# Earlier column loading and retuned SBUF buffer counts in the windowed GNN kernel

A Trainium2 kernel in Tile, reviewed for correctness before it was run.

## The reference

~~~python
import numpy as np
import jax
import jax.numpy as jnp
def _softmax(x, axis=-1):
    return jax.nn.softmax(x, axis=axis)
def _gelu(x):
    return jax.nn.gelu(x, approximate=True)
def _silu(x):
    return jax.nn.silu(x)
def _sigmoid(x):
    return jax.nn.sigmoid(x)
def _layernorm(x, axis=-1, eps=1e-05):
    m = jnp.mean(x, axis=axis, keepdims=True)
    v = jnp.var(x, axis=axis, keepdims=True)
    return (x - m) / jnp.sqrt(v + eps)
def _scatter_add(tgt, idx, src, axis=0):
    return tgt.at[idx].add(src)
def _segment_sum(src, seg, n):
    return jax.ops.segment_sum(src, seg, n)
kernel_name = 'mk_gnn_preln_d1_gnn_r8_57709c'
def setup_inputs(seed: int=0):
    np.random.seed(seed)
    _w = jnp.asarray
    def _rec_inputs():
        import jax
        import jax.numpy as jnp
        _gk = jax.random.key(seed)
        x = -0.0003713 + 1 * jax.random.normal(jax.random.fold_in(_gk, 1), (12500, 128), jnp.float32)
        src = jax.random.randint(jax.random.fold_in(_gk, 2), (200000,), 0, 12500, jnp.int32)
        dst = jax.random.randint(jax.random.fold_in(_gk, 3), (200000,), 0, 12500, jnp.int32)
        _o = jnp.argsort(dst, stable=True)
        src = src[_o]
        dst = dst[_o]
        return (x, src, dst)
    x, src, dst = _rec_inputs()
    def _L0_gnn_setup():
        import jax, jax.numpy as jnp
        import numpy as np
        N, E, D, H = (12500, 75000, 128, 512)
        key = jax.random.key(seed)
        ks = jax.random.split(key, 9)
        s = 0.05
        return {'z': jax.random.normal(ks[0], (N, D), dtype=jnp.float32), 'edge_index': jax.random.randint(ks[1], (2, E), 0, N, dtype=jnp.int64), 'Wg': jax.random.normal(ks[2], (D, D), dtype=jnp.float32) * s, 'Ws': jax.random.normal(ks[3], (D, D), dtype=jnp.float32) * s, 'bg': jnp.zeros((D,), dtype=jnp.float32), 'W1': jax.random.normal(ks[4], (D, H), dtype=jnp.float32) * s, 'b1': jnp.zeros((H,), dtype=jnp.float32), 'W2': jax.random.normal(ks[5], (H, H), dtype=jnp.float32) * s, 'b2': jnp.zeros((H,), dtype=jnp.float32), 'W3': jax.random.normal(ks[6], (H, D), dtype=jnp.float32) * s, 'b3': jnp.zeros((D,), dtype=jnp.float32)}
    _L0_gnn_all = _L0_gnn_setup()
    _L0_gnn_in = {k: v for k, v in _L0_gnn_all.items() if k in ('Wg', 'Ws', 'bg', 'W1', 'b1', 'W2', 'b2', 'W3', 'b3')}
    del _L0_gnn_all
    return {'x': x, 'src': src, 'dst': dst, 'L0_gnn_Wg': _L0_gnn_in['Wg'], 'L0_gnn_Ws': _L0_gnn_in['Ws'], 'L0_gnn_bg': _L0_gnn_in['bg'], 'L0_gnn_W1': _L0_gnn_in['W1'], 'L0_gnn_b1': _L0_gnn_in['b1'], 'L0_gnn_W2': _L0_gnn_in['W2'], 'L0_gnn_b2': _L0_gnn_in['b2'], 'L0_gnn_W3': _L0_gnn_in['W3'], 'L0_gnn_b3': _L0_gnn_in['b3']}
def reference(x, src, dst, L0_gnn_Wg, L0_gnn_Ws, L0_gnn_bg, L0_gnn_W1, L0_gnn_b1, L0_gnn_W2, L0_gnn_b2, L0_gnn_W3, L0_gnn_b3):
    import jax
    import jax.numpy as jnp
    def _L0_gnn_ref(z, edge_index, Wg, Ws, bg, W1, b1, W2, b2, W3, b3):
        import jax, jax.numpy as jnp
        import numpy as np
        N, E, D, H = (12500, 75000, 128, 512)
        src, dst = (edge_index[0], edge_index[1])
        n = z.shape[0]
        msgs = z[src]
        agg = jax.ops.segment_sum(msgs, dst, num_segments=n)
        deg = jax.ops.segment_sum(jnp.ones((src.shape[0],), z.dtype), dst, num_segments=n)
        agg = agg / jnp.maximum(deg, 1.0)[:, None]
        h = jax.nn.relu(agg @ Wg + z @ Ws + bg)
        h = jnp.tanh(h @ W1 + b1)
        h = jnp.tanh(h @ W2 + b2)
        return h @ W3 + b3
    edge_index = jnp.stack([src, dst])
    h = jnp.maximum(_layernorm(x, axis=-1), 0.0)
    x = x + _L0_gnn_ref(h, edge_index, L0_gnn_Wg, L0_gnn_Ws, L0_gnn_bg, L0_gnn_W1, L0_gnn_b1, L0_gnn_W2, L0_gnn_b2, L0_gnn_W3, L0_gnn_b3)
    return x
_drawn_inputs = setup_inputs
def setup_inputs(seed=0):
    import zlib
    import numpy as np
    out = dict(_drawn_inputs(seed))
    spreads = {'L0_gnn_bg': (0.0, 0.1),
     'L0_gnn_b1': (0.0, 0.1),
     'L0_gnn_b2': (0.0, 0.1),
     'L0_gnn_b3': (0.0, 0.1)}
    factors = {}
    for name, (base, spread) in spreads.items():
        noise = np.random.default_rng([zlib.crc32(name.encode()), seed]).standard_normal(out[name].shape)
        drawn = base * np.exp(spread * noise) if base else spread * noise
        out[name] = jnp.asarray(drawn.astype(out[name].dtype))
    for name, factor in factors.items():
        out[name] = (out[name] * factor).astype(out[name].dtype)
    return out
~~~

## The kernel before

This version passed the check below.

Parts that the change does not touch are left out, as marked.

~~~python
from contextlib import ExitStack
import concourse.bass as bass
import concourse.tile as tile
from concourse import mybir
from concourse._compat import with_exitstack
F32 = mybir.dt.float32
BF16 = mybir.dt.bfloat16
I32 = mybir.dt.int32
U8 = mybir.dt.uint8
AF = mybir.ActivationFunctionType
ALU = mybir.AluOpType
AX = mybir.AxisListType
PSUM = bass.MemoryType.PSUM
P = 128
EPS = 1e-5
CPR = 16
BLK = 512
PIECE = 10
GRP = 8
NRAW = 10
RAW0 = 256
STEP = 112
AHEAD = 26
LATE, SOON = 28, 14
LEAD = 24
QUICK = 1312
SPREAD = 8
BEHIND = 2
EVERY = 4
AT = 3
SHARES = 64, 104
FROM, ENDS = 80, (1480, 1540)
MARGIN = 18
TOGETHER = 4
LOADS = 16
TAB_AT = 17728
WINDOWS = ((0, 144), (1496, 88), (1536, 56), (1552, 40))
W_RAW = 160
W = 24
W_MAX = max(W_RAW, *(w for _, w in WINDOWS))
TILE_EVERY = 14
PAST = 255
MAY_BE_OFF = 240
SEEN = 656
TOLD = 14
EARLY, WINDOW_BUFS = 5, 7
NCOPY = 4
GPIECE = 16
GAHEAD = 3
def windowed(ctx, tc, x, src, dst, Wg, Ws, bg, W1, b1, W2, b2, W3, b3, out, flag):
    nc = tc.nc
    N, D = x.shape
    (E,) = src.shape
    H = W1.shape[1]
    HM = H // P
    NT = -(-N // P)
    NP = NT * P
    ROW = CPR * P
    NROW = -(-E // ROW)
    FULL = E // ROW
    REST = E - FULL * ROW
    NCH = -(-E // P)
    LAST = E - (NCH - 1) * P
    NCOL = NROW * CPR
    RAW1 = RAW0 + NRAW * STEP
    per = N * P // E
    assert D == P and H % P == 0 and per * E == N * P and RAW0 % GRP == STEP % GRP == 0
    assert all(c % GRP == 0 for c, _ in WINDOWS) and RAW1 <= WINDOWS[1][0]
    def raw(c):
        return RAW0 <= c < RAW1 and (c - RAW0) % STEP < GRP
    def first(w, span=per):
        return (span - w) // 2
    def window(c):
        if raw(c):
            return per * (c - c % GRP) + first(W_RAW, per * GRP), W_RAW
        w = [w for c0, w in WINDOWS if c0 <= c][-1]
        return per * c + first(w), w
    each = E // N
    spans = [(first(W_RAW, per * GRP) - per * GRP, W_RAW + per * GRP), *((first(w) - per, w + per) for _, w in WINDOWS)]
    off = max(max(-f, f + w) for f, w in spans)
    ahead_of = P + MAY_BE_OFF
    past_end = P * (each + 1) + SEEN
    pad_dst = 2 * N // (PAST + 1) * (PAST + 1) + PAST
    assert each * N == E and pad_dst >= 2 * N - PAST and 0 < NT * P - N < P
    under, over = off + -(-ahead_of // each), off + -(-(SEEN - MAY_BE_OFF) // each)
    assert off + max(under, over) <= PAST
    assert all(under <= n <= N - over or n % (PAST + 1) != PAST for n in range(N))
    lanes = ([], [])
    slots = [c for c in range(AT, NCH, EVERY) if FROM <= c < max(ENDS) and not raw(c)]
    within = [sum(c < end for c in slots) for end in ENDS]
    owed = [0.5] * 3
    for c in slots:
        shares = [n / k * (c < end) for n, k, end in zip(SHARES, within, ENDS)]
        owed = [o + n for o, n in zip(owed, [*shares, 1 - sum(shares)])]
        kind = max(range(3), key=lambda k: owed[k])
        owed[kind] -= 1
        if kind < 2:
            lanes[kind].append(c)
    apart = sum(lanes, [])
    blocks, n = [], 0
    for w in [BLK] * (N // BLK - 1) + [BLK // 2] + [P] * 2 + [P - 16]:
        blocks.append((n, w))
        n += w
    blocks.append((n, N - n))
    assert 0 < N - n <= P
    dram = ctx.enter_context(tc.tile_pool(name="dram", bufs=1, space=bass.MemoryType.DRAM))
    const = ctx.enter_context(tc.tile_pool(name="const", bufs=1))
    raws = ctx.enter_context(tc.tile_pool(name="raws", bufs=1))
    rows_in = ctx.enter_context(tc.tile_pool(name="rows_in", bufs=AHEAD))
    ps_c = ctx.enter_context(tc.tile_pool(name="ps_c", bufs=1, space=PSUM))
    ps_a = ctx.enter_context(tc.tile_pool(name="ps_a", bufs=2, space=PSUM))
    ps_m = ctx.enter_context(tc.tile_pool(name="ps_m", bufs=4, space=PSUM))
    ps_b = ctx.enter_context(tc.tile_pool(name="ps_b", bufs=1, space=PSUM))
    rsrc = const.tile([P, NRAW, GRP], I32, name="rsrc")
    rdst = const.tile([P, NRAW, GRP], I32, name="rdst")
    for t, a in ((rsrc, src), (rdst, dst)):
        a = a[RAW0 * P : RAW1 * P].rearrange("(u e) -> u e", u=NRAW)[:, : GRP * P]
        for u0, u1 in ((0, 1), (1, NRAW)):
            nc.sync.dma_start(t[:, u0:u1], a[u0:u1].rearrange("u (p k) -> p u k", p=P))
    setup = tc.tile_pool(name="setup", bufs=1)
    sp = setup.__enter__()
    jp = sp.tile([P, P], I32, name="jp")
    nc.gpsimd.iota(jp, pattern=[[1, P]], base=0, channel_multiplier=-1)
    lane_i = sp.tile([P, W_MAX], I32, name="lane_i")
    nc.gpsimd.iota(lane_i, pattern=[[1, W_MAX]], base=0, channel_multiplier=0)
    chunk_i = sp.tile([NROW, CPR], I32, name="chunk_i")
    nc.gpsimd.iota(chunk_i, pattern=[[1, CPR]], base=0, channel_multiplier=CPR)
    raw_i = sp.tile([P, NRAW], I32, name="raw_i")
    nc.gpsimd.iota(raw_i, pattern=[[per * STEP, NRAW]], base=window(RAW0)[0], channel_multiplier=0)
    raw_rows = []
    for g in range(NRAW):
        t = raws.tile([P, GRP, D], F32, name=f"raw{g}")
        for j in range(GRP):
            nc.gpsimd.indirect_dma_start(
                out=t[:, j, :], out_offset=None, in_=x,
                in_offset=bass.IndirectOffsetOnAxis(ap=rsrc[:, g, j : j + 1], axis=0),
            )
        raw_rows.append(t)
    ident = const.tile([P, P], F32, name="ident")
    nc.vector.tensor_scalar(ident, jp, 0.0, None, op0=ALU.is_equal)
    eps = const.tile([P, 1], F32, name="eps")
    nc.vector.memset(eps, EPS)
    shared = ps_c.tile([P, BLK], F32, name="shared")
    lane = shared[:, :W_MAX]
    stats_raw = shared[:, BLK - 2 * NRAW * GRP :].rearrange("p (s c) -> p s c", s=2)
    assert W_MAX + 2 * NRAW * GRP <= BLK
    nc.vector.tensor_copy(lane, lane_i)
    def flat(t):
        return t.rearrange("p a b -> p (a b)")
    htab = dram.tile([NP, D], F32, name="htab")
    bytes_at = dram.tile([ahead_of + NROW * ROW + past_end], U8, name="bytes_at")
    tab = const.tile([P, NP], F32, name="tab")
    scol = const.tile([P, NCOL], I32, name="scol")
    places = const.tile([NROW, CPR // EVERY, P], I32, name="places")
    dloc = const.tile([P, NCOL], F32, name="dloc")
    partner = const.tile([P, NROW, CPR // EVERY], F32, name="partner")
    OHS = 5
    oh_bufs = [const.tile([P, GRP, W], F32, name=f"oh{i}") for i in range(OHS)]
    near = const.tile([P, NRAW, GRP], F32, name="near")
    degs = const.tile([P, NT], F32, name="degs")
    found = const.tile([P, NT], F32, name="found")
    firsts = const.tile([NROW, CPR], F32, name="firsts")
    bases = const.tile([NROW, CPR], I32, name="bases")
    zeros = const.tile([P, P], BF16, name="zeros")
    nc.vector.memset(zeros, 0.0)
    begins = const.tile([1, NT], I32, name="begins")
    parity = const.tile([P, 2], F32, name="parity")
# ... lines 168 to 171 left out
    def centre(pool, xt, k, stats, bufs=2):
        nc.vector.tensor_reduce(stats[:, 0], xt, AX.X, ALU.add)
        nc.vector.scalar_tensor_tensor(xt, spread(stats[:, 0], k), -1.0 / D, xt, op0=ALU.mult, op1=ALU.add)
        sq = (pool.tile([P, PIECE, D], F32, name="sq") if bufs > 1 else pool.tile([P, GRP, W_RAW], F32, name="ohr", bufs=1)[:, :, :D])[:, :k]
# ... lines 176 to 185 left out
    with tc.tile_pool(name="ln", bufs=2) as ln:
        def indices(name, a, pad, keep):
            r = sp.tile([NROW, ROW], I32, name="idx_raw")
# ... lines 189 to 200 left out
            else:
                r8 = sp.tile([NROW, ROW], U8, name="r8")
# ... lines 203 to 205 left out
                past = sp.tile([1, max(ahead_of, past_end)], U8, name="past")
# ... lines 207 to 209 left out
            rf = sp.tile([NROW, ROW], F32, name="idx_f")
            nc.vector.tensor_copy(rf, r)
            if name == "dst":
                by_chunk = rf.rearrange("r (q p) -> r q p", p=P)
                nc.vector.tensor_copy(firsts, by_chunk[:, :, 0])
                base = sp.tile([NROW, CPR], F32, name="base")
# ... lines 216 to 221 left out
            for q0 in range(0, CPR, 4):
                p = ps_m.tile([P, 4, P], F32, name="pm")
# ... lines 224 to 226 left out
            if name == "dst":
                firsts_of = sp.tile([NROW, CPR // EVERY, P], F32, name="firsts_of")
                nc.vector.memset(firsts_of[:, :, : P // 2], -1.0)
                nc.vector.tensor_copy(firsts_of[:, :, P // 2 :], by_chunk[:, AT::EVERY, : P // 2])
                p = ps_m.tile([P, 4, P], F32, name="pm")
                for q in range(CPR // EVERY):
                    nc.tensor.transpose(p[:, q, :NROW], firsts_of[:, q, :], ident[:NROW, :NROW])
                nc.vector.tensor_copy(partner, p[:, : CPR // EVERY, :NROW].rearrange("p q r -> p r q"))
        def by_row(t):
            return t.rearrange("p (r q) -> p r q", q=CPR)
        def keep_src(q0, p):
            nc.vector.tensor_copy(by_row(scol)[:, :, q0 : q0 + 4], p)
        def keep_dst(q0, p):
            nc.vector.tensor_copy(by_row(dloc)[:, :, q0 : q0 + 4], p)
        pieces = [(0, 4), (4, PIECE - 4)] + [(t, min(PIECE, NT - t)) for t in range(PIECE, NT, PIECE)]
        for i, (t0, k) in enumerate(pieces):
            xt = ln.tile([P, PIECE, D], F32, name="xt", bufs=3)
            whole = min(N - t0 * P, k * P) // P
            rest = min(N - t0 * P, k * P) - whole * P
            if rest:
                nc.vector.memset(xt[:, whole, :], 0.0)
            nc.sync.dma_start(xt[:, :whole, :], x[t0 * P : (t0 + whole) * P, :].rearrange("(t p) d -> p t d", p=P))
            if rest:
                nc.sync.dma_start(xt[:rest, whole, :], x[(t0 + whole) * P : N, :])
            if i == 1:
                indices("src", src, 0, keep_src)
            stats = ps_a.tile([P, BLK], F32, name="agg")[:, : 2 * k].rearrange("p (s t) -> p s t", s=2)
            xt = xt[:, :k]
            centre(ln, xt, k, stats)
            factors(stats)
            h = ln.tile([P, PIECE, D], F32, name="h", bufs=2)
            scale(h[:, :k], xt, k, stats)
            nc.sync.dma_start(htab[t0 * P : (t0 + k) * P, :].rearrange("(t p) d -> p t d", p=P), h[:, :k])
        number = sp.tile([NROW, CPR], F32, name="number")
        nc.vector.tensor_copy(number, chunk_i)
        lo, hi, more = (sp.tile([NROW, CPR], F32, name=n) for n in ("lo", "hi", "more"))
        w0 = WINDOWS[0][1]
        for t, off in ((lo, first(w0)), (hi, first(w0) + w0 - W)):
            nc.vector.tensor_scalar(t, number, float(per), float(off), op0=ALU.mult, op1=ALU.add)
        for (_, w0), (c0, w) in zip(WINDOWS, WINDOWS[1:]):
            for t, off in ((lo, first(w) - first(w0)), (hi, first(w) + w - first(w0) - w0)):
                nc.vector.tensor_scalar(more, number, float(c0), float(off), op0=ALU.is_ge, op1=ALU.mult)
                nc.vector.tensor_tensor(t, t, more, op=ALU.add)
        nc.vector.tensor_scalar(lo, lo, 0.0, None, op0=ALU.max)
        nc.vector.tensor_scalar(hi, hi, float(N - W), None, op0=ALU.min)
        indices("dst", dst, pad_dst, keep_dst)
        steps = dloc[:, RAW0:RAW1].rearrange("p (u k) -> p u k", k=STEP)
        nc.vector.tensor_copy(near, steps[:, :, :GRP])
        nc.vector.tensor_tensor(
            steps[:, :, :GRP], rdst, raw_i[:, :, None].to_broadcast([P, NRAW, GRP]), op=ALU.subtract
        )
    setup.__exit__(None, None, None)
    wg = const.tile([P, D], F32, name="wg")
    nc.scalar.dma_start(wg, Wg)
    ws = const.tile([P, D], F32, name="ws")
    nc.scalar.dma_start(ws, Ws)
    w1 = const.tile([P, H], F32, name="w1")
    nc.scalar.dma_start(w1, W1)
    w2 = const.tile([P, HM, H], F32, name="w2")
    nc.scalar.dma_start(w2, W2.rearrange("(k p) f -> p k f", p=P))
    w3 = const.tile([P, HM, D], F32, name="w3")
    nc.scalar.dma_start(w3, W3.rearrange("(k p) f -> p k f", p=P))
    bgc = const.tile([P, 1], F32, name="bgc")
    nc.scalar.dma_start(bgc, bg.rearrange("(p o) -> p o", o=1))
    b1c = const.tile([P, HM], F32, name="b1c")
    b2c = const.tile([P, HM], F32, name="b2c")
    for m in range(HM):
        nc.scalar.dma_start(b1c[:, m : m + 1], b1[m * P : (m + 1) * P].rearrange("(p o) -> p o", o=1))
        nc.scalar.dma_start(b2c[:, m : m + 1], b2[m * P : (m + 1) * P].rearrange("(p o) -> p o", o=1))
    b3c = const.tile([P, 1], F32, name="b3c")
    nc.scalar.dma_start(b3c, b3.rearrange("(p o) -> p o", o=1))
    first_only = const.tile([P, 2], F32, name="first_only")
    nc.vector.memset(first_only[:, :1], -1.0)
    nc.vector.memset(first_only[:, 1:], 0.0)
    both_first = const.tile([P, 2], F32, name="both_first")
    nc.vector.memset(both_first[:, :1], 1.0)
    nc.vector.memset(both_first[:, 1:], 0.0)
    ident_ones = const.tile([P, 1], F32, name="ident_ones")
    nc.vector.memset(ident_ones, 1.0)
    ed = ctx.enter_context(tc.tile_pool(name="ed", bufs=3))
    ml = ctx.enter_context(tc.tile_pool(name="ml", bufs=2))
    rows_t, ohs, acc = {}, {}, {}
    class pe:
        def matmul(*a, **k):
            tc.keep_in_program_order(nc.tensor.matmul(*a, **k))
        def transpose(*a, **k):
            tc.keep_in_program_order(nc.tensor.transpose(*a, **k))
    def sp_dma(*a):
        tc.keep_in_program_order(nc.sync.dma_start(*a))
    def gather(c):
        r = rows_in.tile([P, D], F32, name="rows")
        nc.gpsimd.indirect_dma_start(
            out=r, out_offset=None, in_=htab,
            in_offset=bass.IndirectOffsetOnAxis(ap=scol[:, c : c + 1], axis=0),
        )
        rows_t[c] = r
    def offsets(lane, c, p0):
        r, q = divmod(c, CPR)
        kind = (mybir.EngineType.Activation, mybir.EngineType.DVE)[lane]
        loads, vs = nc.values_load_multi_w_load_instructions(
            places[r : r + 1, q // EVERY, p0 : p0 + LOADS], engines=[kind], min_val=TAB_AT,
            max_val=TAB_AT + (N - 1) * 4,
            skip_runtime_bounds_check_because="src holds rows of x, as the indirect DMAs take it to",
        )
        for ld in loads:
            if lane and last:
                tc.add_manual_dep(
                    ld.ins, last[0].ins.name,
                    mybir.DependencyInfo(mybir.DependencyClass.NoSync, mybir.DependencyReason.DATA), reason="issue_after",
                )
            tc.keep_in_program_order(ld)
        vs = [v.with_bounds(min_val=TAB_AT, max_val=TAB_AT + (N - 1) * 4, guaranteed_mod_val=0, out_of_modulus=4) for v in vs]
        return enumerate(vs, p0)
    columns, last = {}, []
    def two(lane, c, p0):
        by_pair = columns[c].rearrange("p (t i) -> p i t", t=2)
        at_v = dict(offsets(lane, c, p0))
        for p in range(p0, p0 + LOADS, 2):
            a, b = (tab[:, bass.ds((at_v[q] - TAB_AT) // 4, 1)] for q in (p, p + 1))
            yield p, by_pair[:, p // 2], a, b
    def column_copies():
        for c in lanes[0]:
            columns[c] = ed.tile([P, P], F32, name="cols1", bufs=3)
            for p0 in range(0, P, LOADS):
                for p, to, a, b in two(0, c, p0):
                    act.activation(to, both_first, AF.Identity, bias=b, scale=a)
                    if (p + 2) % TOGETHER == 0:
                        yield
    def column_pairs():
        for c in lanes[1]:
            columns[c] = ed.tile([P, P], F32, name="cols2", bufs=4)
            for p0 in range(0, P, LOADS):
                for p, to, a, b in two(1, c, p0):
                    last[:] = [tc.keep_in_program_order(nc.vector.scalar_tensor_tensor(
                        to, first_only, a, b.to_broadcast([P, 2]), op0=ALU.mult, op1=ALU.subtract
                    ))]
                yield
    def turn(c):
        pt, both = ps_m.tile([P, 4, P], F32, name="pm"), columns.pop(c)
        pe.transpose(pt[:, 0, :], both, ident)
        r = ed.tile([P, D], F32, name="turned", bufs=4)
        act.activation(r, pt[:, 0, :], AF.Copy, scale=-1.0 if c in lanes[0] else 1.0)
        rows_t[c] = r
    class act:
        def activation(*a, **k):
            tc.keep_in_program_order(nc.scalar.activation(*a, **k))
        def copy(*a):
            tc.keep_in_program_order(nc.scalar.copy(*a))
    def raw_stats(i):
        return stats_raw[:, :, i * GRP : (i + 1) * GRP]
    def raw_scaled(i):
        h = raw_rows[i]
        scale(h, h, GRP, raw_stats(i))
        for j in range(GRP):
            rows_t[RAW0 + i * STEP + j] = h[:, j]
    nearby, newest = {}, []
    def onehot(g):
        k = min(GRP, NCH - g * GRP)
        is_raw = raw(g * GRP)
        w = W_RAW if is_raw else W
        oh = ed.tile([P, GRP, W_RAW], F32, name="ohr", bufs=1) if is_raw else oh_bufs[g % OHS]
        newest[:] = [nc.vector.tensor_tensor(
            oh[:, :k, :w], lane[:, None, :w].to_broadcast([P, k, w]),
            dloc[:, g * GRP : g * GRP + k][:, :, None].to_broadcast([P, k, w]), op=ALU.is_equal,
        )]
        for c in range(g * GRP, g * GRP + k):
            if c in lanes[0] or c in lanes[1]:
                r, q = divmod(c, CPR)
                nc.vector.scalar_tensor_tensor(
                    oh[:, c % GRP, :W], lane[:, :W], partner[:, r, q // EVERY : q // EVERY + 1], oh[:, c % GRP, :W],
                    op0=ALU.is_equal, op1=ALU.subtract,
                )
        ohs[g] = oh
    def told_begins():
        less = flat(ed.tile([P, GRP, W_RAW], F32, name="ohr", bufs=1)).bitcast(U8)
        less = less[:NROW, : NT * CPR].rearrange("r (t q) -> r t q", q=CPR)
        nc.vector.scalar_tensor_tensor(
            less, firsts[:, None, :].to_broadcast([NROW, NT, CPR]), 1.0 / P,
            lane[:NROW, :NT, None].to_broadcast([NROW, NT, CPR]), op0=ALU.mult, op1=ALU.is_lt,
        )
        many = degs[:NROW, :]
        nc.vector.tensor_reduce(many, less, AX.X, ALU.add)
        p = flat(ps_m.tile([P, 4, P], F32, name="pm"))
        pe.matmul(p[:1, :NT], ident_ones[:NROW], many, start=True, stop=True)
        nc.vector.tensor_scalar(begins, p[:1, :NT], float(P), float(ahead_of - P - MAY_BE_OFF), op0=ALU.mult, op1=ALU.add)
    told = {}
    def seen(t):
        if t % TOLD == 0:
            u = min(t + TOLD, NT)
            loads, vs = nc.values_load_multi_w_load_instructions(
                begins[:1, t:u], engines=[mybir.EngineType.SP], min_val=0, max_val=NCH * P,
                skip_runtime_bounds_check_because="a count of chunks is at most the number of chunks",
            )
            for ld in loads:
                tc.keep_in_program_order(ld)
            told.update(enumerate(vs, t))
        w = ed.tile([P, SEEN], U8, name="nearby", bufs=WINDOW_BUFS)
        at_v = bytes_at[bass.ds(told.pop(t), (P - 1) * each + SEEN)]
        sp_dma(w, bass.AP(tensor=at_v.tensor, offset=at_v.offset, ap=[[each, P], [1, SEEN]]))
        nearby[t] = w
    def tallied(t):
        w = nearby.pop(t)
        done = nc.vector.tensor_scalar(
            w, w, parity[:, t % 2 : t % 2 + 1], None, op0=ALU.is_equal, op1=ALU.add, accum_out=found[:, t : t + 1]
        )
        if newest:
            tc.add_manual_dep(
                done.ins, newest[0].ins.name,
                mybir.DependencyInfo(mybir.DependencyClass.NoSync, mybir.DependencyReason.DATA), reason="issue_after",
            )
        if t % 4 == 3 or t == NT - 1:
            some = slice(t // 4 * 4, t + 1)
            nc.vector.tensor_scalar(degs[:, some], found[:, some], 1.0, None, op0=ALU.max)
            nc.vector.reciprocal(degs[:, some], degs[:, some])
    def checked():
        u = dloc[:, RAW0:RAW1].rearrange("p (u k) -> p u k", k=STEP)
        parts = [(dloc[:, :RAW0], W), (u[:, :, GRP:], W), (u[:, :, :GRP], W_RAW), (near, W)]
        parts += [(dloc[:, RAW1 : NCH - 1], W), (dloc[:LAST, NCH - 1 : NCH], W)]
        k = len(parts)
        ext = const.tile([P, 2, k], F32, name="ext")
        nc.vector.memset(ext, 0.0)
        for i, (part, w) in enumerate(parts):
            rows = LAST if i == k - 1 else P
            axis = AX.XY if len(part.shape) == 3 else AX.X
            nc.vector.tensor_reduce(ext[:rows, 0, i : i + 1], part, axis, ALU.min)
            nc.vector.tensor_reduce(ext[:rows, 1, i : i + 1], part, axis, ALU.max)
            e = ext[:rows, 1, i : i + 1]
            nc.vector.tensor_scalar(e, e, -1.0, float(w - 1), op0=ALU.mult, op1=ALU.add)
        worst = const.tile([P, 2], F32, name="worst")
        nc.vector.tensor_reduce(worst[:, :1], ext, AX.XY, ALU.min)
        nc.vector.tensor_scalar(worst[:, :1], worst[:, :1], 0.0, None, op0=ALU.is_lt)
        return worst
    def outside(worst):
        k = N - (NT - 1) * P
        nc.vector.tensor_reduce(worst[:, 1:], found[:, : NT - 1], AX.X, ALU.add)
        nc.vector.tensor_tensor(worst[:k, 1:], worst[:k, 1:], found[:k, NT - 1 :], op=ALU.add)
        p = flat(ps_m.tile([P, 4, P], F32, name="pm"))
        pe.matmul(p[:1, :2], ident_ones, worst, start=True, stop=True)
        missed = const.tile([1, 1], F32, name="missed")
        nc.vector.tensor_scalar(missed, p[:1, 1:2], float(E), None, op0=ALU.not_equal)
        nc.vector.tensor_tensor(flag, p[:1, :1], missed, op=ALU.max)
    reach = [[] for _ in blocks]
    for c in range(NCH):
        lo, w = window(c)
        for b, (n, m) in enumerate(blocks):
            if lo < n + m and lo + w > n:
                reach[b].append(c)
    rds = {}
    def count(b):
        n, m = blocks[b]
        t0, t1 = n // P, -(-(n + m) // P)
        dg = flat(ps_m.tile([P, 4, P], F32, name="pm"))
        for t in range(t0, t1):
            pe.transpose(dg[:, (t - t0) * P : (t - t0 + 1) * P], degs[:, t : t + 1].to_broadcast([P, P]), ident)
        rd = ml.tile([P, BLK], F32, name="rd", bufs=2)
        act.copy(rd[:, :m], dg[:, n - t0 * P : n - t0 * P + m])
        rds[b] = rd
    across = [[c for c in reach[b] if c in reach[b + 1]] for b in range(len(blocks) - 1)] + [[]]
    inside = [[c for c in cs if c not in across[b] and (b == 0 or c not in across[b - 1])] for b, cs in enumerate(reach)]
    assert all(sum(c in cs for cs in across + inside) == 1 for c in range(NCH))
    edge = {}
# ... lines 488 to 513 left out
    def cleared(pool, name, w):
        t = pool.tile([P, BLK], F32, name=name)
# ... lines 516 to 519 left out
    def add(c):
# ... lines 521 to 523 left out
        if c in across[b]:
# ... lines 525 to 531 left out
            if c == across[b][-1]:
                sums = ed.tile([P, 288], F32, name="sums", bufs=4)
# ... lines 534 to 564 left out
    def own(s):
        n0 = s * BLK
        k = -(-min(BLK, N - n0) // P)
        hb = ml.tile([P, BLK // P, D], F32, name="xb")
        sp_dma(hb[:, :k], htab[n0 : n0 + k * P, :].rearrange("(t p) d -> p t d", p=P))
        owns[s] = hb
    def own_turned(s):
        k = -(-min(BLK, N - s * BLK) // P)
        hb = owns.pop(s)
        pt = ps_m.tile([P, BLK // P, P], F32, name="pm")
# ... lines 575 to 577 left out
    def own_part(b):
        n0, n = blocks[b]
        whole = n // P
        if n == BLK:
            xb = ml.tile([P, BLK // P, D], F32, name="xb")
        else:
            xb = ml.tile([P, -(-n // P), D], F32, name=f"xs{b}", bufs=1)
# ... lines 585 to 595 left out
    def mean(b):
# ... lines 597 to 599 left out
        mTs[b] = ml.tile([P, size], F32, name=f"mT_{size}", bufs=bufs)
        merged(b, mTs[b])
    def part0(b):
# ... lines 603 to 605 left out
        p0 = flat(ps_m.tile([P, 4, P], F32, name="pm"))
# ... lines 607 to 610 left out
        h0s[b] = ml.tile([P, size], F32, name=f"h0_{size}", bufs=bufs)
        act.activation(h0s[b][:, :n], p0[:, :n], AF.Relu, bias=bgc)
    def part1(b, spread):
        n, mm, hop = costs(b)
        size, bufs = wide(b)
        h0, h1s[b] = h0s.pop(b), ml.tile([P, HM, size], F32, name=f"h1_{size}", bufs=bufs)
        for m in range(HM):
# ... lines 618 to 620 left out
            p1 = flat(ps_m.tile([P, 4, P], F32, name="pm"))
            pe.matmul(p1[:, :n], w1[:, m * P : (m + 1) * P], h0[:, :n], start=True, stop=True)
            act.activation(h1s[b][:, m, :n], p1[:, :n], AF.Tanh, bias=b1c[:, m : m + 1])
    def part2(b):
# ... lines 625 to 628 left out
        h1, h2s[b] = h1s.pop(b), ml.tile([P, HM, size], F32, name=f"h2_{size}", bufs=bufs)
        for m in range(HM):
            p2 = flat(ps_m.tile([P, 4, P], F32, name="pm"))
# ... lines 632 to 637 left out
    def part3(b):
        n, mm, hop = costs(b)
        h2 = h2s.pop(b)
        p3 = flat(ps_m.tile([P, 4, P], F32, name="pm"))
# ... lines 642 to 645 left out
        h3s[b] = ml.tile([P, size], F32, name=f"h3_{size}", bufs=bufs)
        act.activation(h3s[b][:, :n], p3[:, :n], AF.Identity, bias=b3c)
    def part4(b):
# ... lines 649 to 653 left out
        po = ps_m.tile([P, BLK // P, P], F32, name="pm")
# ... lines 655 to 658 left out
        o = ml.tile([P, BLK // P, D], F32, name="o")
# ... lines 660 to 681 left out
    def load_times(lane):
# ... lines 683 to 685 left out
        step = (use[-1] - use[0]) // max(1, len(use) - 1)
        use = [max(FROM - 46 + MARGIN, use[0] - step), *use]
        some = LOADS if lane else TOGETHER
        for i in range(len(lanes[lane])):
            for k in range(P // some):
                yield max(1, use[i] + (use[i + 1] - use[i]) * k * some // P - (MARGIN + GRP if lane else MARGIN))
    loading = [
        (loads, list(load_times(i))) for i, loads in enumerate((column_copies(), column_pairs()))
    ]
    turns = sorted((max(1, sum(o < c for o in order) - MARGIN // 2), c) for c in apart)
    work, done, nxt, behind = [], 0, 0, 0
    ngrp = -(-NCH // GRP)
# ... lines 698 to 719 left out
    told_begins()
    for t in range(EARLY):
        seen(t)
    counted = 0
    for c in range(NCH):
# ... lines 725 to 727 left out
        if c % GRP == 0 and g + 2 < ngrp:
# ... lines 729 to 733 left out
            if 2 <= g < 2 + NRAW:
                centre(ed, raw_rows[g - 2], GRP, raw_stats(g - 2), bufs=1)
            if g == 2 + NRAW + 5:
                factors(stats_raw)
# ... lines 738 to 771 left out
        if c % TILE_EVERY == 1 and c // TILE_EVERY < NT:
            tallied(c // TILE_EVERY)
            if c // TILE_EVERY == NT - 1:
                outside(worst)
            if c // TILE_EVERY + EARLY < NT:
                seen(c // TILE_EVERY + EARLY)
        if c % 2 == 1 and c // 2 + 1 < nown:
            own_turned(c // 2 + 1)
# ... lines 780 to 791 left out
def general(ctx, tc, x, src, dst, Wg, Ws, bg, W1, b1, W2, b2, W3, b3, out):
    nc = tc.nc
    N, D = x.shape
    (E,) = src.shape
    H = W1.shape[1]
    HM = H // P
    assert D == P and H % P == 0
    NT = -(-N // P)
    NP = NT * P
    TAIL = N - (NT - 1) * P
    NR = NP + P
    ROW = CPR * P
    NROW = -(-E // ROW)
    FULL = E // ROW
    REST = E - FULL * ROW
    NGROUP = -(-E // (NCOPY * P))
    assert NROW <= P and NT <= P and TAIL < P and REST
    dram = ctx.enter_context(tc.tile_pool(name="g_dram", bufs=1, space=bass.MemoryType.DRAM))
    const = ctx.enter_context(tc.tile_pool(name="g_const", bufs=1))
    keep = ctx.enter_context(tc.tile_pool(name="g_keep", bufs=1))
    htab = dram.tile([NP, D], F32, name="htab")
    agg = [dram.tile([NR, D], F32, name=f"agg{j}") for j in range(NCOPY)]
    jp = const.tile([P, P], I32, name="jp")
    nc.gpsimd.iota(jp, pattern=[[1, P]], base=0, channel_multiplier=-1)
    ident = const.tile([P, P], F32, name="ident")
    nc.vector.tensor_scalar(ident, jp, 0.0, None, op0=ALU.is_equal)
    before = const.tile([P, P], F32, name="before")
    nc.vector.tensor_scalar(before, jp, 0.0, None, op0=ALU.is_lt)
    lane_i = const.tile([P, P], I32, name="lane_i")
    nc.gpsimd.iota(lane_i, pattern=[[1, P]], base=0, channel_multiplier=0)
    lane = const.tile([P, P], BF16, name="lane")
    nc.vector.tensor_copy(lane, lane_i)
    spare_i = const.tile([P, 1], I32, name="spare_i")
    nc.gpsimd.iota(spare_i, pattern=[[1, 1]], base=NP, channel_multiplier=1)
    spare = const.tile([P, 1], F32, name="spare")
    nc.vector.tensor_copy(spare, spare_i)
    eps = const.tile([P, 1], F32, name="eps")
# ... lines 829 to 831 left out
    for i, (t0, nt) in enumerate(pieces):
        xt = keep.tile([P, nt, D], F32, name=f"x{i}")
# ... lines 834 to 841 left out
    cols_pool = tc.tile_pool(name="g_cols", bufs=1)
    cols = cols_pool.__enter__()
    setup = tc.tile_pool(name="g_setup", bufs=1)
    sp = setup.__enter__()
    raw = {}
    for name, a, pad in (("src", src, 0), ("dst", dst, N)):
        r = sp.tile([NROW, ROW], I32, name=f"{name}_raw")
# ... lines 849 to 855 left out
    wg = const.tile([P, D], F32, name="wg")
    nc.scalar.dma_start(wg, Wg)
    ws = const.tile([P, D], F32, name="ws")
    nc.scalar.dma_start(ws, Ws)
    w1 = const.tile([P, H], F32, name="w1")
    nc.scalar.dma_start(w1, W1)
    w2 = const.tile([P, HM, H], F32, name="w2")
    nc.scalar.dma_start(w2, W2.rearrange("(k p) f -> p k f", p=P))
    w3 = const.tile([P, HM, D], F32, name="w3")
    nc.scalar.dma_start(w3, W3.rearrange("(k p) f -> p k f", p=P))
    bgc = const.tile([P, 1], F32, name="bgc")
    nc.scalar.dma_start(bgc, bg.rearrange("(p o) -> p o", o=1))
    b1c = const.tile([P, HM], F32, name="b1c")
    b2c = const.tile([P, HM], F32, name="b2c")
# ... lines 870 to 872 left out
    b3r = const.tile([P, D], F32, name="b3r")
    nc.scalar.dma_start(b3r, bass.AP(tensor=b3.tensor, offset=b3.offset, ap=[[0, P], [1, D]]))
    ZC = NR * D // P // 9
    zero = sp.tile([P, ZC], F32, name="zero")
# ... lines 877 to 882 left out
    NCOL = NROW * CPR
    dcol = cols.tile([P, NROW, CPR], F32, name="dcol")
    scol = cols.tile([P, NROW, CPR], I32, name="scol")
    ps_tr = tc.tile_pool(name="g_ps_tr", bufs=2, space=PSUM)
    pst = ps_tr.__enter__()
    for name, col in (("src", scol), ("dst", dcol)):
        rf = sp.tile([NROW, ROW], F32, name=f"{name}_f", tag="rf")
        nc.vector.tensor_copy(rf, raw[name])
        for q0 in range(0, CPR, 4):
            p = pst.tile([P, 4, P], F32, name="tr")
# ... lines 893 to 897 left out
    to_spare = cols.tile([P, NCOL], F32, name="to_spare")
    nc.vector.tensor_scalar(to_spare, dcol, -1.0, spare, op0=ALU.mult, op1=ALU.add)
    dint = sp.tile([P, NCOL], I32, name="dint")
    nc.vector.tensor_copy(dint, dcol)
    part = sp.tile([P, NCOL], I32, name="part")
    nc.vector.tensor_scalar(part, dint, P - 1, None, op0=ALU.bitwise_and)
    dlow = cols.tile([P, NCOL], BF16, name="dlow")
    nc.vector.tensor_copy(dlow, part)
    part2 = sp.tile([P, NCOL], I32, name="part2", tag="part")
    nc.vector.tensor_scalar(part2, dint, 7, None, op0=ALU.logical_shift_right)
    dhigh = cols.tile([P, NCOL], BF16, name="dhigh")
    nc.vector.tensor_copy(dhigh, part2)
    hT = []
    with tc.tile_pool(name="g_ln", bufs=2) as ln:
        for i, (t0, nt) in enumerate(pieces):
            st = ln.tile([P, GPIECE, 6], F32, name="st")
            mv = ln.tile([P, GPIECE, 2], F32, name="mv")
# ... lines 915 to 917 left out
            rstd = ln.tile([P, GPIECE], F32, name="rstd")
            shift = ln.tile([P, GPIECE], F32, name="shift")
# ... lines 920 to 924 left out
            h = ln.tile([P, GPIECE, D], F32, name="h")
# ... lines 926 to 930 left out
            ht = keep.tile([P, nt * P], F32, name=f"hT{i}")
            for a in range(0, nt, 4):
                k = min(4, nt - a)
                p = pst.tile([P, 4, P], F32, name="tr")
# ... lines 935 to 943 left out
    rdeg = keep.tile([P, NT], F32, name="rdeg")
    G = NCOPY
    with (
        tc.tile_pool(name="g_ed", bufs=2) as ed,
        tc.tile_pool(name="g_ed_in", bufs=GAHEAD + 1) as ed_in,
        tc.tile_pool(name="g_ps_b", bufs=2, space=PSUM) as ps_b,
        tc.tile_pool(name="g_ps_s", bufs=2, space=PSUM) as ps_s,
        tc.tile_pool(name="g_ps_d", bufs=1, space=PSUM) as ps_d,
    ):
        deg = ps_d.tile([P, NT], F32, name="deg")
        def gather(g):
            rows = ed_in.tile([P, G, D], F32, name="rows")
# ... lines 956 to 962 left out
        def add(g, rows):
            cs = slice(g * G, (g + 1) * G)
            across = ps_b.tile([P, G, P], F32, name="across")
# ... lines 966 to 968 left out
            same = ed.tile([P, G, P], F32, name="same")
# ... lines 970 to 972 left out
            dup = ed.tile([P, G, P], F32, name="dup")
            nc.vector.tensor_tensor(dup, same, before[:, None, :].to_broadcast([P, G, P]), op=ALU.mult)
            cnt = ed.tile([P, G], F32, name="cnt")
            nc.vector.tensor_reduce(cnt, dup, AX.X, ALU.add)
            off = ed.tile([P, G], F32, name="off")
            nc.vector.scalar_tensor_tensor(off, cnt, 0.0, to_spare[:, cs], op0=ALU.is_gt, op1=ALU.mult)
            idx = ed.tile([P, G], I32, name="idx", bufs=4)
            nc.vector.tensor_tensor(idx, off, dcol[:, cs], op=ALU.add)
            sums = ps_s.tile([P, G, D], F32, name="sums")
            for j in range(G):
                nc.tensor.matmul(sums[:, j, :], same[:, j, :], rows[:, j, :], start=True, stop=True)
            sums_sb = ed.tile([P, G, D], F32, name="sums_sb", bufs=4)
# ... lines 985 to 990 left out
            low = ed.tile([P, G, P], BF16, name="low")
# ... lines 992 to 995 left out
            high = ed.tile([P, G, NT], BF16, name="high")
# ... lines 997 to 1013 left out
    with (
        tc.tile_pool(name="g_ml_in", bufs=3) as ml_in,
        tc.tile_pool(name="g_ml", bufs=2) as ml,
        tc.tile_pool(name="g_ps_t", bufs=2, space=PSUM) as ps_t,
        tc.tile_pool(name="g_ps_m", bufs=4, space=PSUM) as ps_m,
        tc.tile_pool(name="g_ps_o", bufs=2, space=PSUM) as ps_o,
    ):
        for t0 in range(0, NT, 4):
# ... lines 1022 to 1024 left out
            parts = ml_in.tile([P, NCOPY, 4, D], F32, name="parts")
# ... lines 1026 to 1030 left out
            mean = ml.tile([P, 4, D], F32, name="mean")
            nc.vector.tensor_tensor(mean[:, :k], parts[:, 0, :k], parts[:, 1, :k], op=ALU.add)
            other = ml.tile([P, 4, D], F32, name="other")
# ... lines 1034 to 1038 left out
            pt = ps_t.tile([P, 4, P], F32, name="pt")
            for t in range(k):
                nc.tensor.transpose(pt[:, t, :], mean[:, t, :], ident)
            mT = ml.tile([P, 4 * P], F32, name="mT")
            nc.vector.tensor_copy(mT[:, :n], pt[:, :k, :].rearrange("p t n -> p (t n)"))
            p0 = ps_m.tile([P, 4 * P], F32, name="pm")
            nc.tensor.matmul(p0[:, :n], ws, hT[i][:, a * P : a * P + n], start=True, stop=False)
            nc.tensor.matmul(p0[:, :n], wg, mT[:, :n], start=False, stop=True)
            h0 = ml.tile([P, 4 * P], F32, name="h0")
            nc.scalar.activation(h0[:, :n], p0[:, :n], AF.Relu, bias=bgc)
            h1 = ml.tile([P, HM, 4 * P], F32, name="h1")
            for m in range(HM):
                p1 = ps_m.tile([P, 4 * P], F32, name="pm")
                nc.tensor.matmul(p1[:, :n], w1[:, m * P : (m + 1) * P], h0[:, :n], start=True, stop=True)
                nc.scalar.activation(h1[:, m, :n], p1[:, :n], AF.Tanh, bias=b1c[:, m : m + 1])
            h2 = ml.tile([P, HM, 4 * P], F32, name="h2")
            for m in range(HM):
                p2 = ps_m.tile([P, 4 * P], F32, name="pm")
# ... lines 1057 to 1062 left out
            po = ps_o.tile([P, 4, D], F32, name="po")
# ... lines 1064 to 1069 left out
            o = ml.tile([P, 4, D], F32, name="o")
# ... lines 1071 to 1078 left out
def gnn_kernel(ctx: ExitStack, tc: tile.TileContext, *args):
    nc = tc.nc
    keep = ctx.enter_context(tc.tile_pool(name="flags", bufs=1))
    flag = keep.tile([1, 1], I32, name="flag")
# ... lines 1083 to 1088 left out
_INS = [
# ... lines 1090 to 1092 left out
_OUTS = [((12500, 128), "float32")]
def kernel(**inputs):
# ... lines 1095 to 1101 left out
    for name in _INS:
        a = _np.ascontiguousarray(inputs[name])
        arrays[f"in_{name}_dram"] = a
        args.append(nc.dram_tensor(f"in_{name}_dram", a.shape, _mybir.dt.from_np(a.dtype), kind="ExternalInput").ap())
    for i, (shape, dtype) in enumerate(_OUTS):
        dt = _mybir.dt.from_np(_np.dtype(dtype))
        args.append(nc.dram_tensor(f"out_{i}_dram", shape, dt, kind="ExternalOutput").ap())
# ... lines 1109 to 1114 left out
~~~

## The change

The change starts the on-chip column path sooner. `MARGIN` goes from 18 to 28, so columns of `tab` are fetched, transposed and turned into rows further ahead of the chunk that consumes them. `cols1`, `cols2` and `turned` get more buffers to hold the extra work in flight. One `nearby` window buffer is given up to pay for the space, and the arithmetic is unchanged.

~~~diff
--- before.py
+++ after.py
@@ -29,9 +29,9 @@
 EVERY = 4
 AT = 3
 SHARES = 64, 104
 FROM, ENDS = 80, (1480, 1540)
-MARGIN = 18
+MARGIN = 28
 TOGETHER = 4
 LOADS = 16
 TAB_AT = 17728
 WINDOWS = ((0, 144), (1496, 88), (1536, 56), (1552, 40))
@@ -42,9 +42,9 @@
 PAST = 255
 MAY_BE_OFF = 240
 SEEN = 656
 TOLD = 14
-EARLY, WINDOW_BUFS = 5, 7
+EARLY, WINDOW_BUFS = 5, 6
 NCOPY = 4
 GPIECE = 16
 GAHEAD = 3
 def windowed(ctx, tc, x, src, dst, Wg, Ws, bg, W1, b1, W2, b2, W3, b3, out, flag):
@@ -345,17 +345,17 @@
             a, b = (tab[:, bass.ds((at_v[q] - TAB_AT) // 4, 1)] for q in (p, p + 1))
             yield p, by_pair[:, p // 2], a, b
     def column_copies():
         for c in lanes[0]:
-            columns[c] = ed.tile([P, P], F32, name="cols1", bufs=3)
+            columns[c] = ed.tile([P, P], F32, name="cols1", bufs=4)
             for p0 in range(0, P, LOADS):
                 for p, to, a, b in two(0, c, p0):
                     act.activation(to, both_first, AF.Identity, bias=b, scale=a)
                     if (p + 2) % TOGETHER == 0:
                         yield
     def column_pairs():
         for c in lanes[1]:
-            columns[c] = ed.tile([P, P], F32, name="cols2", bufs=4)
+            columns[c] = ed.tile([P, P], F32, name="cols2", bufs=6)
             for p0 in range(0, P, LOADS):
                 for p, to, a, b in two(1, c, p0):
                     last[:] = [tc.keep_in_program_order(nc.vector.scalar_tensor_tensor(
                         to, first_only, a, b.to_broadcast([P, 2]), op0=ALU.mult, op1=ALU.subtract
@@ -363,9 +363,9 @@
                 yield
     def turn(c):
         pt, both = ps_m.tile([P, 4, P], F32, name="pm"), columns.pop(c)
         pe.transpose(pt[:, 0, :], both, ident)
-        r = ed.tile([P, D], F32, name="turned", bufs=4)
+        r = ed.tile([P, D], F32, name="turned", bufs=6)
         act.activation(r, pt[:, 0, :], AF.Copy, scale=-1.0 if c in lanes[0] else 1.0)
         rows_t[c] = r
     class act:
         def activation(*a, **k):
~~~

## The check

The check is the build for the chip, then a run in the instruction-level simulator with its race detector on. The run must end, and the outputs must be finite and agree with the reference within bounds. The ways it can end:

A. it passes
B. a data race: two accesses to the same memory (SBUF, PSUM or DRAM) that nothing orders, a PSUM bank conflict among them
C. a semaphore race: a wait that different increments can meet, or an increment or clear that is not ordered with a wait and can change what the wait sees
D. deadlock or hang: instructions wait on each other for ever, whether the build finds the cycle, the simulator stops, or the run times out
E. NaN or inf turns up in an output or on the way
F. wrong values: finite, but they differ from the reference by more than the check allows
G. a read of memory that was never written or still holds another tile's data, or an access out of bounds
H. the build refuses the kernel: no space, an operand or instruction that the hardware rules do not allow, or a check of the builder such as low-precision accumulation
I. the chip stops the program with an error

## The review, before the run

**SBUF space.** The change adds one `cols1`, two `cols2` and two `turned` slots of 512 B each, which is 2560 B. It frees one 656 B `nearby` slot, about 672 B padded.
- The visible tiles come to about 87.0 KB for `const`, 40,960 B for `raws` and 13,312 B for `rows_in`. About 71.5 KB remains of the roughly 208 KiB usable on trn2 (the Trainium skill, "SBUF — State Buffer").
- `ed` becomes about 21,950 B. `rd`, `xb`, `xs*` and `o` take 15,360 B.
- The sizes from `wide(b)` are hidden. One 512-wide set plus 11,264 B of narrow ones gives about 71.1 KB. That fits with six windows and not with seven, which would explain `WINDOW_BUFS = 6`. It is tight but plausible.

**`nearby` slots.** `EARLY` is 5, and `seen(k + 5)` follows `tallied(k)`. With six slots it reuses the slot of tile k-1, whose reader `tallied(k - 1)` is already earlier in the program. There is no cycle with the ordered SP queue.

**`cols1`, `cols2`, `turned` slots.**
- A lane 1 column finishes loading about 36 positions before use and is turned 14 before. One fill takes about 11 positions, so three or four are alive, against six.
- A lane 0 column waits about 14 positions with an 18-position fill, so two are alive, against four.
- About two `turned` tiles are alive, with short bursts, against six.
- Ordered PE and ACT work should not block on slots.

**Address arithmetic.** `(at_v[q] - TAB_AT) // 4` is relative to `tab`. The enlarged pools open after `const`, so `tab` does not move. Index bounds are unchanged.

**Numerics, PSUM, semaphores.** No formula or PSUM pool changes. Tile generates the waits.

**When `tab` is complete (least trusted).** `tab` is read through a dynamic slice that can hit any of 12,500 columns. Its apparent writer is `own_turned(s)`, one 512-column block at a time. In the chunk loop this is `if c % 2 == 1 and c // 2 + 1 < nown: own_turned(c // 2 + 1)`. With 25 blocks, the last is written at c = 47. Tile orders a read only after writes traced before it. A column read traced earlier sees never-written SBUF, and the later write merely waits for that read.

First load times follow from the lane assignment:
- The shares give 83 to neither lane, 87 to lane 1 and 91 to lane 0.
- In `order` positions the first uses are 87 and 90, with steps of about 11 and 18. So `use[0] - step` is about 76 and 72.
- Before: 76 - (18 + 8) = 50 and 72 - 18 = 54. Both fall just after c = 47.
- After: 76 - (28 + 8) = 40 and 72 - 28 = 44. Both fall before c = 47.

The guard `max(FROM - 46 + MARGIN, use[0] - step)` does not help. It evaluates to 62 and is inactive. Even when active it allows lane 0 at 34 and lane 1 at 26.

If a position corresponds to the loop index within a few chunks, the first lane 1 batches, beginning at 40, read `tab` before its last blocks exist. `AHEAD` = `LEAD` + `BEHIND` = 24 + 2 suggests such a small lag. Around c = 40, rows from about 10,752 up are missing, roughly 14% of random sources. A batch of 16 then almost surely hits some.

Those bytes are NaN in the simulator. The NaN column passes through `scalar_tensor_tensor` and the identity transpose into `rows_t`, and the one-hot matmul spreads it, since 0 × NaN is NaN. `flag` is computed from indices and counts, so the fallback would not replace the result.

The loop lines that consume `loading` are hidden. A guard on c, or a lag of at least seven positions, would make the change safe. That is the main case for a pass.

Chances: A 35%, B 2%, C 1%, D 5%, E 40%, F 3%, G 6%, H 7%, I 1%.
Forecast: E

## The result

The version read memory that it had not written, or went out of bounds.

~~~text
RuntimeError: Attempt to read data for sbuf tensor tab_357 (id: 25) accessed memory that's uninitialized
~~~

## The repair

A later version passed the same check. Against the failing version:

~~~diff
--- before.py
+++ after.py
@@ -682,19 +682,19 @@
     def load_times(lane):
         use = [sum(o < c for o in order) for c in lanes[lane]]
         if not use:
             return
         step = (use[-1] - use[0]) // max(1, len(use) - 1)
         use = [max(FROM - 46 + MARGIN, use[0] - step), *use]
         some = LOADS if lane else TOGETHER
         for i in range(len(lanes[lane])):
             for k in range(P // some):
-                yield max(1, use[i] + (use[i + 1] - use[i]) * k * some // P - (MARGIN + GRP if lane else MARGIN))
+                yield max(FROM - 30, use[i] + (use[i + 1] - use[i]) * k * some // P - (MARGIN + GRP if lane else MARGIN))
     loading = [
         (loads, list(load_times(i))) for i, loads in enumerate((column_copies(), column_pairs()))
     ]
     turns = sorted((max(1, sum(o < c for o in order) - MARGIN // 2), c) for c in apart)
     work, done, nxt, behind = [], 0, 0, 0
     ngrp = -(-NCH // GRP)
     now = at = 0
     def store(upto):
         while stores and stores[0][0] <= upto:
~~~

## Why

**The fault.** The column path reads `tab` before all of `tab` has been filled. The slice `tab[:, bass.ds((at_v[q] - TAB_AT) // 4, 1)]` is built in `two` and read by the `act.activation` of `column_copies` and the `scalar_tensor_tensor` of `column_pairs`. Its offset comes from `src`, so any of the 12,500 columns may be wanted on the first batch. Raising `MARGIN` to 28 moved the first batches ahead of the last fill.

**When `tab` is full.** The body of `own_turned` is partly left out, but it appears to write `tab` one 512-column block at a time. With N = 12,500 there are 25 blocks, 0 to 24. The loop calls `own_turned(c // 2 + 1)` at odd `c`, so block 24 is written in the trip c = 47.

**When the loads start.** The lane assignment counts out to 87 as the first lane 1 chunk and 91 as the first lane 0 chunk. If `order` leaves out only the raw and lane chunks, their positions are 87 and 90. The average steps are 11 and 18, so `load_times` puts 76 and 72 in front of the lists.
- Before, with MARGIN 18, lane 1 began at 76 - 26 = 50 and lane 0 at 72 - 18 = 54.
- After, with MARGIN 28, lane 1 has 76 - 36 = 40, and its batches fall at 40, 41, 42, 44, 45, 46, 48 and 49. Lane 0 begins at 72 - 28 = 44.

The existing floor, `max(FROM - 46 + MARGIN, use[0] - step)`, is 62 and stays below both 76 and 72. It also grows with `MARGIN`, which is then subtracted again, so even when active it holds lane 0 only to 34 and lane 1 only to 26, before the fill.

**How the message comes about.** Tile makes a read wait for writes traced before it. A read traced before `own_turned` of its block waits for nothing there; the later write waits for the read instead. If time 40 is the trip c = 40, blocks 21 to 24 (columns from 10,752 up) are still missing. That is about 14% of the rows, so sixteen random sources hit one about nine times in ten, and the following batches raise the odds. The simulator then reports that `tab_357` "accessed memory that's uninitialized".

**The repair.** One line changes: `yield max(1, ...)` becomes `yield max(FROM - 30, ...)`. The floor is now 50, the first load time of the version that passed. Loads due earlier are held to 50. If a load time matches the trip `c` to within two trips, they are traced after the last fill and Tile then orders them after it. On that reading it is a cure for this shape, because the reads now follow the writes; the check is not merely silenced. The constant is hand-set, however. It is not derived from the block count or from `own_turned`'s pace, so another N or `FROM` could bring the fault back.

**What is unrelated.** The new counts for `cols1`, `cols2`, `turned` and `WINDOW_BUFS`, and the earlier `turns`, all remain in the passing version. So does `MARGIN = 28`, which still brings later columns forward.

**Not settled.** The lines that consume `loading` are left out, so the exact offset between a load time and the trip `c` is not shown. The message does not say which lane or batch read first.

## On a chip

Yes, by the code: no wait puts the column read after the write of its block, so the read would take whatever those SBUF bytes held, and wrong rows could enter the sums. `flag` is built from indices and counts and does not look at `tab`, so the visible guard would not notice. Not run on a chip.

## The review in hindsight

The review found the cause and its arithmetic. It compared the last fill at c = 47 with first loads at 40 and 44, and saw that the floor of 62 is inactive. It then chose E instead of G.

The wrong step is "The NaN column passes through `scalar_tensor_tensor`". This assumed that the read would be let through and the fault would first show as a NaN downstream. The simulator stopped at the read itself. The review's own words, "A column read traced earlier sees never-written SBUF", describe case G, which got only 6%. The place where the fault occurs is the operand read of the dynamic slice built in `two`, before any arithmetic on the value.

A smaller flaw: "almost surely hits some" overstates one batch of sixteen, for which 14% missing gives about 91%.

## What to carry to other kernels

When a prefetch distance grows, compute the new earliest issue time and compare it with the trip in which the last piece of the source is written. Tile orders a read only after writes traced before it, so a data-dependent read that may touch any piece of a table filled piecewise must be traced after the whole fill. Check that any floor on the start time, after every later subtraction, still lies after the last fill. When forecasting, name the first bad access: here the simulator reported the unwritten read itself, before any NaN could spread.
